# A change to a kernel

A Trainium2 kernel in raw Bass. Each change is traced through the code before it is run; then its result is given, and at the end why.

## The inputs

From the reference program:

~~~python
kernel_name = 'mk_flamingo_gated_d2_seqx_r4_3ed9f8'
~~~

The reference program's inputs, by name, type and shape:

~~~text
x: float32 [4, 512, 256]
ctx_1024: float32 [4, 1601, 256]
mask_1x1xSxS2_ik0: int32 [1, 1, 512, 1601]
g_xattn: float32 [2]
g_ffn: float32 [2]
L0_xattn_Wq: float32 [256, 1024]
L0_xattn_Wk: float32 [256, 1024]
L0_xattn_Wv: float32 [256, 1024]
L0_xattn_Wo: float32 [1024, 256]
L0_ffn_qw: float32 [256, 256]
L0_ffn_qb: float32 [256]
L0_ffn_kw: float32 [256, 64]
L0_ffn_kb: float32 [64]
L0_ffn_vw: float32 [256, 64]
L0_ffn_vb: float32 [64]
L0_ffn_ow: float32 [256, 256]
L0_ffn_ob: float32 [256]
L0_ffn_gate_w: float32 [256, 8]
L0_ffn_w1: float32 [8, 256, 512]
L0_ffn_w2: float32 [8, 512, 256]
L0_ffn_norm1_w: float32 [256]
L0_ffn_norm2_w: float32 [256]
L1_xattn_w_out: float32 [256, 256]
L1_xattn_b_out: float32 [256]
L1_ffn_W_qkv: float32 [256, 768]
L1_ffn_b_qkv: float32 [768]
L1_ffn_W_gate: float32 [256, 8]
L1_ffn_b_gate: float32 [8]
L1_ffn_W_experts: float32 [8, 256, 256]
L1_ffn_b_experts: float32 [8, 256]
~~~

## The kernel

This version passes the check below. Parts that the changes do not touch are left out, as marked.

~~~python
import math
import numpy as np
import concourse.bass as bass
from concourse import mybir
from contextlib import ExitStack
B, S, D = 4, 512, 256
CTX = 1601
HEADS = 16
WIDE = 64
SLIM = 16
KV_HEADS = 4
EXPERTS, FFN = 8, 512
CAPACITY = int(1.25 * B * S * 2 / EXPERTS)
P = 128
BANK = 512
QT = S // P
FT = D // P
LN_EPS, RMS_EPS = 1e-5, 1e-6
MASKED = -1e20
GROUP = 4
PAD = P // GROUP
PAIRS = HEADS // 2
CTX_TILE = 124
CTX_TILES = [(k, min(CTX_TILE, CTX - k)) for k in range(0, CTX, CTX_TILE)]
CHUNK = 401
CTX_CHUNKS = [400 * c for c in range(4)]
MASKED_SECOND = CTX - 2 * CHUNK
SELF_TILES = [(k, P) for k in range(0, S, P)]
NKT = len(CTX_TILES)
GROUPS = HEADS // GROUP
RING = 3
SLOTTED = EXPERTS * CAPACITY
TOKENS = CAPACITY // P
HALF = CAPACITY // 2
HOP = 0.2
SLACK = 0.0
AHEAD = 0.3
F32, BF16, I32 = mybir.dt.float32, mybir.dt.bfloat16, mybir.dt.int32
ALU, ACT, AX = mybir.AluOpType, mybir.ActivationFunctionType, mybir.AxisListType
C_IDENT, C_TIE, C_EARLIER, C_STRIP, C_SCATTER = 0, P, P + EXPERTS, 2 * P + EXPERTS, (2 + GROUPS) * P + EXPERTS
C_BASE = C_SCATTER + GROUP * SLIM
C_SPARE = C_BASE + EXPERTS
C_ALL = C_SPARE + QT
STRIP = np.array([PAD * h + 1 + d for h in range(GROUP) for d in range(SLIM)])
KV_MAJOR = np.array([[(GROUP * kv + j) * SLIM + d for kv in range(KV_HEADS) for d in range(SLIM)] for j in range(GROUPS)])
HEAD_MAJOR = np.arange(D).reshape(GROUPS, GROUP * SLIM)
def lay_out(inputs):
    def a(name):
        return np.asarray(inputs[name])
    def tiles(w):
        return np.ascontiguousarray(w.reshape(-1, P, w.shape[-1]).transpose(1, 0, 2))
    def in_strips(w, places):
        out = np.zeros((w.shape[0], len(places), P), w.dtype)
        for g, place in enumerate(places):
            out[:, g, STRIP] = w[:, place]
        return out.reshape(w.shape[0], -1)
    def padded(w, places):
        out = np.zeros((len(places), P, w.shape[-1]), w.dtype)
        for g, place in enumerate(places):
            out[g, STRIP - 1] = w[place]
        return np.ascontiguousarray(out.transpose(1, 0, 2))
# ... lines 62 to 71 left out
    pair = np.stack([a("L0_xattn_Wq"), a("L0_xattn_Wk"), a("L0_xattn_Wv")])
    pair = pair.reshape(3, FT, P, PAIRS, P)
    pair = pair.transpose(3, 2, 0, 1, 4).reshape(PAIRS, P, 3, D)
    ctx = a("ctx_1024")
    ctx_v = np.ones((B, GROUPS, CTX, GROUP, PAD), np.float32)
# ... lines 77 to 82 left out
    arrays = {
# ... lines 84 to 87 left out
        "w_pair": np.ascontiguousarray(pair), "L0_xattn_Wo": a("L0_xattn_Wo"),
        "gqa_w": tiles(np.concatenate([in_strips(a("L0_ffn_qw"), KV_MAJOR), in_strips(kw, alone), a("L0_ffn_vw")], 1)),
        "ow": padded(a("L0_ffn_ow"), KV_MAJOR), "w_out": padded(a("L1_xattn_w_out").T, HEAD_MAJOR),
        "gate0": tiles(a("L0_ffn_gate_w")), "gate1": tiles(a("L1_ffn_W_gate")),
        "w1": np.stack([tiles(w) for w in a("L0_ffn_w1")]),
        "w2": np.stack([tiles(w) for w in a("L0_ffn_w2")]),
        "wqkv": tiles(np.concatenate([in_strips(wqkv[:, :D], HEAD_MAJOR), in_strips(wqkv[:, D:2 * D], HEAD_MAJOR),
                                      wqkv[:, 2 * D:]], 1)),
        "we": np.ascontiguousarray(a("L1_ffn_W_experts").reshape(EXPERTS, FT, P, D).transpose(2, 0, 1, 3)),
# ... lines 97 to 106 left out
class Slots:
    def __init__(self, count):
        self.free, self.turn = [()] * count, 0
    def take(self):
        i = self.turn % len(self.free)
        self.turn += 1
        return i
class Step:
    def __init__(self, pe=0.0, use=(), slots=0, needs=(), name=None, early=0.0, mark=None, late=0.0):
        self.pe, self.use, self.slots, self.needs, self.name = pe, use, slots, needs, name
        self.early, self.mark, self.late = early, mark, late
class Pace:
    def __init__(self):
        self.pe = 0.0
        self.lane = {"ve": 0.0, "sc": 0.0, "po": 0.0}
        self.ring = [0.0] * RING
        self.done, self.picked = {}, []
    def start(self, step):
        if any(unit not in self.done for unit in step.needs):
            return None
        at = max([self.pe] + [self.done[unit] for unit in step.needs]) if step.pe else max(
            [0.0] + [self.done[unit] for unit in step.needs])
        if step.slots:
            at = max(at, sorted(self.ring)[step.slots - 1])
        return at
    def wish(self, step):
        at = self.start(step)
        if at is not None and step.slots and step.use:
            at = max(at, self.lane[step.use[0][0]] - step.pe - AHEAD)
        return at
    def accept(self, step):
        at = self.start(step)
        end = at + step.pe
        if step.pe:
            self.pe = end
        last, marked = end, end
        self.picked = sorted(range(RING), key=lambda i: self.ring[i])[:step.slots]
        for i, (lane, time) in enumerate(step.use):
            ready = last + HOP - (step.early if i == 0 else 0.0) if i == 0 or lane != step.use[i - 1][0] else last
            last = self.lane[lane] = max(self.lane[lane], ready) + time
            if i < step.slots:
                self.ring[self.picked[i]] = last + HOP
            if step.mark is None or i <= step.mark:
                marked = last + HOP
        if not step.use:
            for i in self.picked:
                self.ring[i] = end + HOP
        if step.name:
            self.done[step.name] = marked + step.late
            self.done[step.name + ("all",)] = last + HOP + step.late
class Stream:
    def __init__(self, items, total, lead=0.0):
        self.items, self.total, self.lead, self.done = items, total, lead, 0.0
        self.step = next(items, None)
    def take(self, pace):
        pace.accept(self.step)
        self.done += max(self.step.pe, 0.05)
        self.step = next(self.items, None)
    def progress(self):
        return self.done / self.total - self.lead
def weave(streams, needed, pace):
    while any(s.step for s in needed):
        ready = [(pace.wish(s.step), s) for s in streams if s.step]
        ready = [(at, s) for at, s in ready if at is not None]
        first = max(min(at for at, s in ready), pace.pe)
        min((s for at, s in ready if at <= first + SLACK), key=Stream.progress).take(pace)
COUNTS = {
    "setup": (0, 1, 2, 11),
    "mask_keys": (0, 0, 2, 0), "mask_rows": (0, 0, 1, 0),
    "ln": (0, 1, 14, 0), "turn": (1, 1, 0, 0),
    "kproj": (1, 1, 1, 0), "qproj": (1, 1, 1, 0), "vproj": (1, 1, 0, 0),
    "maxa": (1, 0, 1, 0), "nega": (0, 0, 1, 0), "rowa": (1, 1, 0, 0),
    "scorea": (1, 1, 0, 1), "pva": (1, 0, 0, 0), "taila": (0, 1, 0, 0), "suma": (1, 0, 5, 0),
    "outa": (1, 0, 1, 0),
    "ones": (0, 0, 0, 1),
    "projq": (1, 2, 2, 0), "projk": (1, 1, 1, 0), "projqk": (1, 2, 2, 0), "v2": (1, 0, 1, 0), "v4": (1, 0, 1, 0),
    "strip": (1, 1, 1, 0), "cast_k": (0, 0, 0, 1),
    "maxb": (1, 0, 1, 0), "max3": (1, 0, 1, 0), "negb": (0, 0, 1, 0), "rowb": (1, 0, 1, 0),
    "scoreb": (2, 2, 0, 0), "pvb": (1, 0, 0, 0), "tailb": (0, 1, 4, 0),
    "outb": (1, 0, 2, 0), "rms1": (0, 1, 10, 0), "gate2": (1, 1, 25, 0), "ranks": (1, 0, 24, 0),
    "turn_e": (1, 1, 0, 0), "up": (1, 1, 0, 0), "down": (1, 0, 1, 0), "mix": (0, 0, 8, 0), "rms2": (0, 1, 14, 0),
    "gate4": (1, 1, 19, 0), "turn_comb": (1, 1, 0, 0), "bias4": (1, 0, 1, 0), "expert4": (1, 0, 4, 0),
}
LANES = ("tensor", "scalar", "vector", "pool")
def counted(unit):
    t, s, v, p = COUNTS[unit[0]] if unit[0] in COUNTS else (0, 0, 0, 0)
    if unit[0] == "scorea" and unit[3] == 0:
        p = 0
    if unit[0] in ("kproj", "vproj") and unit[3] == 1:
        s = 2
    return t, s, v, p
def landing(unit):
    k = unit[0]
    if k in ("load_pair", "load_wo", "load_up", "load_down", "load_rows", "store_rows"):
        return f"{k}{unit[-1] % 2}", 1
    if k in ("load_k", "load_v"):
        return f"{k}{unit[2] % 2}", {"load_k": 1, "load_v": 2}[k]
    if k in ("load_x", "gather"):
        return f"{k}{unit[1]}", {"load_x": 1, "gather": 2 * QT}[k]
    fixed = {"load_const": 3, "load_small": 10, "load_ctxT": 1, "mask_keys_in": 2, "mask_rows_in": 1, "load_gqa": 3,
             "clear": 3, "scatter": 2 * QT, "load_w4": 2, "load_we": 1, "store_x": 1}
    alike = {"mask_keys_in": "mask_in", "mask_rows_in": "mask_in"}
    return (alike.get(k, k), fixed[k]) if k in fixed else None
class Plan:
    def __init__(self):
        self.order = []
        self.bank, self.bank_free, self.second_free = {}, {}, {}
        self.slot, self.slot_free = {}, {}
        self.tile_free, self.sums_free = {}, {}
        build_order(self)
        self.begin, self.end, self.landed = {}, {}, {}
        total, sums = [0] * 4, {}
        for unit in self.order:
            for i, n in enumerate(counted(unit)):
                self.begin[LANES[i], unit] = total[i]
                total[i] += n
                self.end[LANES[i], unit] = total[i]
            how = landing(unit)
            if how:
                sums[how[0]] = sums.get(how[0], 0) + 16 * how[1]
                self.landed[unit] = (how[0], sums[how[0]])
        self.landings = sums
def build_order(plan):
    order, pace = plan.order, Pace()
    expo_a, expo_2, expo_3, expo_4 = Slots(3), Slots(2), Slots(2), Slots(2)
    slot_free = [()] * RING
    free = {n: () for n in ("outT_a", "outT2", "outT3", "outT4", "ctxT", "raw_a", "raw_b", "pv_a", "pv_b", "col_a",
                            "xnT_a", "xnT2", "xnT3", "xnT4", "chosen", "kB", "qB", "xn_a", "k2", "v2", "v4", "we", "neg2",
                            "neg3", "neg4", "b3", "b4")}
    pair_free, wo_free, k_free, va_free, neg_free = ([(), ()] for _ in range(5))
    k3_free, v3_free, k4_free = ([(), ()] for _ in range(3))
    def in_slot(unit, lane):
        i = pace.picked[0]
        plan.bank[unit], plan.bank_free[unit] = i, slot_free[i]
        slot_free[i] = ((lane, unit),)
        return unit
    def in_slots(unit, first, second):
        i, j = pace.picked
        plan.bank[unit], plan.bank_free[unit], plan.second_free[unit] = (i, j), slot_free[i], slot_free[j]
        slot_free[i], slot_free[j] = ((first, unit),), ((second, unit),)
        return unit
    def on(unit, *marks):
        plan.tile_free[unit] = tuple(marks)
        return unit
    def emit(*units):
        order.extend(units)
        return units[-1]
    def pair_at(b, p, n):
        at = b * PAIRS + p + n
        return (at // PAIRS, at % PAIRS) if 0 <= at < B * PAIRS else None
    def group_at(b, g, n):
        at = b * GROUPS + g + n
        return (at // GROUPS, at % GROUPS) if 0 <= at < B * GROUPS else None
    def wide_prep():
        for b in range(B):
            for p in range(PAIRS):
                s, before = p % 2, pair_at(b, p, -2)
                gate = (("pva", *before, NKT - 1),) if before else ()
                if p == 0:
                    yield Step(use=(("ve", 3.0),), needs=gate, name=("ln", 1, b), late=2.0)
                    emit(on(("ln", 1, b), *free["xn_a"]))
                    yield Step(2.0, (("sc", 1.05),), 1, (("ln", 1, b),), ("turn", 1, b))
                    turn = emit(on(in_slot(("turn", 1, b), "scalar"), *free["xnT_a"]))
                    free["xn_a"] = (("tensor", turn),)
                for c in range(2):
                    yield Step(2.75, (("sc", 0.85), ("ve", 1.0)), 1, gate)
                    emit(on(in_slot(("kproj", b, p, c), "scalar"), *k_free[s], *free["kB"]))
                yield Step(1.75, (("sc", 0.6), ("ve", 0.45)), 1, (("turn", 1, b),), ("qproj", b, p))
                unit = emit(on(in_slot(("qproj", b, p), "scalar"), *k_free[s], *free["qB"]))
                if p == PAIRS - 1:
                    free["xnT_a"] = (("tensor", unit),)
                for j in range(2):
                    yield Step(3.5, (("sc", 1.0 if j == 0 else 0.8),), 1, (), ("vproj", b, p, j))
                    unit = emit(on(in_slot(("vproj", b, p, j), "scalar"), *va_free[s]))
                    pair_free[s] = (("tensor", unit),)
                if p == PAIRS - 1:
                    free["ctxT"] = (("tensor", unit),)
                for q in range(QT):
                    for c in range(4):
                        yield Step(0.25, (("ve", 1.0),), 1, (("qproj", b, p),), ("maxa", b, p, q, c))
                        unit = emit(in_slot(("maxa", b, p, q, c), "vector"))
                free["kB"] = free["qB"] = (("tensor", unit),)
                yield Step(use=(("ve", 0.3),), needs=(unit,), name=("nega", b, p))
                emit(on(("nega", b, p), *free["col_a"]))
                yield Step(0.3, (("sc", 0.55),), 1, (("nega", b, p),), ("rowa", b, p))
                unit = emit(on(in_slot(("rowa", b, p), "scalar"), *neg_free[s]))
                free["col_a"] = (("tensor", unit),)
    def wide_main(b):
        for p in range(PAIRS):
            s, before, two_on = p % 2, pair_at(b, p, -1), pair_at(b, p, 2)
            yield Step(needs=(("rowa", b, p),))
            if p == PAIRS - 1 and b + 1 < B:
                emit(on(("load_ctxT", b + 1), *free["ctxT"]))
            if two_on:
                emit(on(("load_pair", *two_on), *pair_free[s]))
            summed = (("suma", *before),) if before else ()
            def values_of(k):
                unit = on(("pva", b, p, k), *pv_left)
                expo_a.free[plan.slot["scorea", b, p, k]] = (("tensor", unit), ("pool", ("scorea", b, p, max(k, 1))))
                return unit
            pv_left = free["pv_a"]
            for k in range(NKT + 1):
                if k < NKT:
                    unit = ("scorea", b, p, k)
                    yield Step(1.15, (("sc", 1.03),) + ((("po", 2.35),) if k else ()), 1,
                               summed if k == 2 else (), unit, mark=0)
                    in_slot(unit, "scalar")
                    i = expo_a.take()
                    plan.slot[unit], plan.slot_free[unit] = i, expo_a.free[i]
                    plan.sums_free[unit] = tuple(("tensor", u) for u in summed)
                    emit(unit)
                    if k == NKT - 1:
                        k_free[s] = neg_free[s] = (("tensor", unit),)
                if k:
                    unit = ("pva", b, p, k - 1)
                    yield Step(0.97, (("sc", 0.6),) if k == NKT else (), 0,
                               (("scorea", b, p, k - 1), ("vproj", b, p, 1)) + (summed if k == NKT else ()), unit)
                    emit(values_of(k - 1))
            va_free[s] = (("tensor", unit),)
            tail = emit(on(("taila", b, p), *free["raw_a"]))
            free["pv_a"] = (("scalar", tail),)
    def wide_output():
        for b in range(B):
            for p in range(PAIRS):
                two_on = pair_at(b, p, 2)
                if b == p == 0:
                    for other in range(2):
                        emit(on(("load_wo", 0, other)))
                yield Step(0.95, (("ve", 2.9),), 1, (("pva", b, p, NKT - 1), ("scorea", b, p, NKT - 1, "all")),
                           ("suma", b, p))
                unit = emit(on(in_slot(("suma", b, p), "vector"), *free["outT_a"]))
                free["raw_a"] = (("vector", unit),)
                yield Step(1.75, (("ve", 1.13),), 1, (("suma", b, p),), ("outa", b, p))
                unit = emit(in_slot(("outa", b, p), "vector"))
                free["outT_a"] = wo_free[p % 2] = (("tensor", unit),)
                if two_on:
                    emit(on(("load_wo", *two_on), *wo_free[p % 2]))
    def slim_maxima(blk, b, g):
# ... lines 345 to 351 left out
            yield Step(use=(("ve", 0.3),), needs=(unit,), name=("negb", b, g))
            last = emit(on(("negb", b, g), *free["neg3"]))
        else:
            made = ("projk", b) if blk == 2 else ("projqk", b, g)
            for q in range(QT):
                for hp in range(2):
                    last = ("maxb", blk, b, g, q, hp)
                    yield Step(0.28, (("ve", 1.23),), 1, (made,), last)
                    emit(on(in_slot(last, "vector"), *free[f"neg{blk}"]))
            if blk == 4:
                free["b4"] = (("tensor", last),)
        yield Step(0.35, (("ve", 0.7),), 1, (last,), ("rowb", blk, b, g))
        unit = emit(in_slot(("rowb", blk, b, g), "vector"))
        free[f"neg{blk}"] = (("tensor", unit),)
    def slim_main(blk, b, g):
        tiles = NKT if blk == 3 else QT
        expo = {2: expo_2, 3: expo_3, 4: expo_4}[blk]
        pv, raw, outT = "pv_a" if blk == 3 else "pv_b", "raw_a" if blk == 3 else "raw_b", f"outT{blk}"
        pv_left, out_left = free[pv], free[outT]
        valued = {2: (("v2", b),), 3: (), 4: (("v4", b),)}[blk]
        for k in range(tiles + 1):
            if k < tiles:
                unit = ("scoreb", blk, b, g, k)
                yield Step(1.95 if blk == 3 else 1.0, (("sc", 1.02), ("sc", 1.02)), 2, (("rowb", blk, b, g),), unit,
                           early=0.43 if blk == 3 else 0.0)
                in_slots(unit, "scalar_first", "scalar")
                i = expo.take()
                plan.slot[unit], plan.slot_free[unit] = i, expo.free[i]
                emit(unit)
                if k == tiles - 1 and blk != 2:
                    (k3_free if blk == 3 else k4_free)[g % 2] = (("tensor", unit),)
            if k:
                unit = ("pvb", blk, b, g, k - 1)
                yield Step(0.97, (("sc", 0.6), ("ve", 2.3)) if k == tiles else (), 0, (("scoreb", blk, b, g, k - 1),) + valued, unit)
                emit(on(unit, *pv_left))
                expo.free[plan.slot["scoreb", blk, b, g, k - 1]] = (("tensor", unit),)
        if blk == 3:
            v3_free[g % 2] = (("tensor", unit),)
        else:
            free[f"v{blk}"] = (("tensor", unit),)
        tail = emit(on(("tailb", blk, b, g), *free[raw], *out_left))
        free[pv], free[raw] = (("scalar", tail),), (("vector", tail),)
    def project_out(blk, b, *needs):
        yield Step(7.2 if blk != 4 else 2.2, (("ve", 2.3),), 1,
                   (("pvb", blk, b, GROUPS - 1, (NKT if blk == 3 else QT) - 1),) + needs, ("outb", blk, b))
        unit = emit(in_slot(("outb", blk, b), "vector"))
        free[f"outT{blk}"] = (("tensor", unit),)
    def norm_turned(blk, b, needs, *marks):
        yield Step(use=(("ve", 3.0),), needs=needs, name=("ln", blk, b), late=2.0)
        emit(on(("ln", blk, b), *marks))
        yield Step(2.0, (("sc", 1.05),), 1, (("ln", blk, b),), ("turn", blk, b))
        emit(on(in_slot(("turn", blk, b), "scalar"), *free[f"xnT{blk}"]))
    def two_made(b):
        if b == 0:
            emit(("ones", 2))
        yield from norm_turned(2, b, (("outa", b, PAIRS - 1),), ("dma", ("clear",)))
        for j in range(2):
            yield Step(3.5, (("sc", 1.2), ("ve", 0.85)), 1, (("turn", 2, b),), ("projq", b, j))
            emit(on(in_slot(("projq", b, j), "scalar"), *free["k2"]))
        yield Step(1.75, (("sc", 0.6), ("ve", 0.45)), 1, (("turn", 2, b),), ("projk", b))
        emit(on(in_slot(("projk", b), "scalar"), *free["k2"]))
        yield Step(0.8, (("ve", 0.5),), 1, (("turn", 2, b),), ("v2", b))
        emit(on(in_slot(("v2", b), "vector"), *free["v2"]))
        for g in range(GROUPS):
            yield from slim_maxima(2, b, g)
    def two_used(b):
        for g in range(GROUPS):
            yield from slim_main(2, b, g)
        free["k2"] = (("tensor", ("scoreb", 2, b, GROUPS - 1, QT - 1)),)
        yield from project_out(2, b)
        yield Step(use=(("ve", 4.0),), needs=(("outb", 2, b),), name=("rms1", b), late=2.0)
        emit(("rms1", b))
        yield Step(2.0, (("sc", 1.05),), 1, (("rms1", b),), ("turn", 20, b))
        emit(on(in_slot(("turn", 20, b), "scalar"), ("tensor", ("v2", b))))
        yield Step(2.0, (("sc", 1.5), ("ve", 8.0)), 1, (("turn", 20, b),), ("gate2", b))
        gate = emit(on(in_slot(("gate2", b), "scalar"), *free["chosen"]))
        free["xnT2"] = (("tensor", gate),)
        yield Step(0.6, (("ve", 6.0),), 1, (("gate2", b),), ("ranks", b))
        unit = emit(in_slot(("ranks", b), "vector"))
        free["chosen"] = (("tensor", unit),)
        emit(("scatter", b))
    def experts_fill(wide_done):
        hidden_free, xT_free = [wide_done] * 2, [wide_done] * 2
        out_free = [wide_done] * 2
        def turned(e):
            for f in range(FT):
                yield Step(1.3, (("sc", 0.7),), 1, (), ("turn_e", e, f))
                unit = emit(on(in_slot(("turn_e", e, f), "scalar"), *xT_free[e % 2]))
                if f == 1 and e + 2 < EXPERTS:
                    emit(on(("load_rows", e + 2), ("tensor", unit)))
        def risen(e):
            for m in range(FFN // P):
                yield Step(2.2, (("sc", 0.75),), 1, (("turn_e", e, 1),), ("up", e, m))
                unit = emit(on(in_slot(("up", e, m), "scalar"), *hidden_free[e % 2]))
                if m == FFN // P - 1:
                    xT_free[e % 2] = (("tensor", unit),)
                    if e + 2 < EXPERTS:
                        emit(on(("load_up", e + 2), ("tensor", unit)))
        def fallen(e):
            for j in range(2):
                yield Step(5.2 if j == 0 else 3.5, (("ve", 0.8),), 1, (("up", e, FFN // P - 1),))
                unit = emit(on(in_slot(("down", e, j), "vector"), *out_free[e % 2]))
                if j:
                    hidden_free[e % 2] = (("tensor", unit),)
                    store = emit(on(("store_rows", e), ("vector", unit)))
                    out_free[e % 2] = (("dma", store),)
                    if e + 2 < EXPERTS:
                        emit(on(("load_down", e + 2), ("tensor", unit)))
        yield from turned(0)
        yield from turned(1)
        yield from risen(0)
        for e in range(EXPERTS):
            if e + 1 < EXPERTS:
                yield from risen(e + 1)
            if e + 2 < EXPERTS:
                yield from turned(e + 2)
            yield from fallen(e)
        for i in range(2):
            expo_3.free[i] = (("tensor", unit_of_last_down),)
    unit_of_last_down = ("down", EXPERTS - 1, 1)
    def masks_fill(slim_done):
        emit(on(("mask_keys_in",), *slim_done))
        yield Step(use=(("ve", 4.0),), name=("mask_keys",), late=15.0)
        unit = emit(("mask_keys",))
        emit(on(("mask_rows_in",), ("vector", unit)))
        yield Step(use=(("ve", 4.0),), needs=(unit,), name=("mask_rows",))
        unit = emit(("mask_rows",))
        for s in range(2):
            k3_free[s] = v3_free[s] = (("vector", unit),)
        free["b3"] = slim_done
        free["xnT3"] = slim_done
        for g in range(2):
            load_keys(0, g)
    def load_keys(b, g):
        emit(on(("load_k", b, g), *k3_free[g % 2]), on(("load_v", b, g), *v3_free[g % 2]))
    def mixes():
        for b in range(B):
            yield Step(use=(("ve", 4.2),), needs=(("max3", 0, 0, b, 0, 0),) if b else (), name=("mix", b), late=3.0)
            emit(("mix", b))
            yield Step(use=(("ve", 6.5),), needs=(("mix", b),), name=("rms2", b), late=2.0)
            emit(("rms2", b))
        emit(on(("load_w4",), *mixed))
    def three_made():
        for b in range(B):
            for g in range(GROUPS):
                s, before = g % 2, group_at(b, g, -2)
                gate = (("pvb", 3, *before, NKT - 1),) if before else ()
                if g == 0:
                    yield from norm_turned(3, b, gate + (("rms2", b),), *([("tensor", ("turn", 3, b - 1))] if b else []))
                yield Step(0.5, (("sc", 0.6), ("ve", 0.45)), 1, gate + (("turn", 3, b),), ("strip", b, g))
                cast = on(("cast_k", b, g), *free["b3"])
                strip = emit(cast, on(in_slot(("strip", b, g), "scalar"), *k3_free[s], *free["b3"]))
                if g == GROUPS - 1:
                    free["xnT3"] = (("tensor", strip),)
                yield from slim_maxima(3, b, g)
    def three_used(b):
        for g in range(GROUPS):
            two_on = group_at(b, g, 2)
            yield from slim_main(3, b, g)
            if two_on:
                load_keys(*two_on)
        yield from project_out(3, b, *((("turn", 3, b + 1),) if b + 1 < B else ()))
    def four_made(b):
        if b == 0:
            emit(on(("ones", 4), *free["v4"]))
        emit(on(("load_we", b, 0), *free["we"]))
        yield from norm_turned(4, b, (("outb", 3, b),))
        for g in range(GROUPS):
            before = group_at(b, g, -2)
            yield Step(3.5, (("sc", 1.2), ("ve", 0.85)), 1,
                       (("turn", 4, b),) + ((("scoreb", 4, *before, QT - 1),) if before else ()), ("projqk", b, g))
            emit(on(in_slot(("projqk", b, g), "scalar"), *k4_free[g % 2], *free["b4"]))
            yield from slim_maxima(4, b, g)
    def four_used(b):
        yield Step(3.5, (("ve", 1.2),), 1, (("turn", 4, b),), ("v4", b))
        emit(on(in_slot(("v4", b), "vector"), *free["v4"]))
        for g in range(GROUPS):
            yield from slim_main(4, b, g)
        yield from project_out(4, b, ("expert4", b, EXPERTS - 1))
        emit(("store_x", b))
    def four_experts(b):
        yield Step(2.0, (("ve", 6.0),), 1, (("turn", 4, b),), ("gate4", b))
        emit(in_slot(("gate4", b), "vector"))
        yield Step(0.5, (("sc", 0.5),), 1, (("gate4", b),), ("turn_comb", b))
        unit = emit(on(in_slot(("turn_comb", b), "scalar"), *free["raw_b"]))
        free["raw_b"] = (("tensor", ("bias4", b)),)
        yield Step(0.8, (("ve", 1.1),), 1, (unit,), ("bias4", b))
        emit(in_slot(("bias4", b), "vector"))
        for e in range(EXPERTS):
            yield Step(3.5, (("ve", 1.95),), 1, (("bias4", b),), ("expert4", b, e))
            unit = emit(in_slot(("expert4", b, e), "vector"))
            if e == EXPERTS // 2 - 1:
                emit(on(("load_we", b, 1), ("tensor", unit)))
        free["we"] = (("tensor", unit),)
        free["xnT4"] = (("tensor", unit), ("tensor", ("projqk", b, GROUPS - 1)), ("tensor", ("v4", b)))
    emit(("load_const",), ("load_x", 0), ("load_ctxT", 0), ("load_pair", 0, 0), ("load_pair", 0, 1), ("setup",),
         ("load_small",), ("load_gqa",), ("load_x", 1), ("clear",), ("load_x", 2), ("load_x", 3))
    made, output = Stream(wide_prep(), 190.0, 0.125), Stream(wide_output(), 22.0, 0.125)
    for b in range(B + 1):
        made.done = output.done = 0.0
        needed = [Stream(wide_main(b), 222.0)] if b < B else [output]
        if b:
            needed += [Stream(two_made(b - 1), 18.0, 0.1), Stream(two_used(b - 1), 50.0)]
        if b == B:
            wide_done = (("tensor", ("outa", B - 1, PAIRS - 1)),)
            emit(*(on((f"load_{n}", e), *wide_done) for e in range(2) for n in ("up", "down")))
        weave([made, output] + needed, needed, pace)
    slim_done = (("tensor", ("gate2", B - 1)),)
    emit(*(on(("load_rows", e), *wide_done) for e in range(2)))
    fill = [Stream(experts_fill(wide_done), 156.0), Stream(masks_fill(slim_done), 1.0)]
    weave(fill, fill, pace)
    emit(*(on(("gather", b), ("tensor", unit_of_last_down)) for b in range(B)))
    mixed = (("vector", ("mix", B - 1)),)
    for s in range(2):
        k4_free[s] = expo_4.free[s] = mixed
    free["v4"] = free["we"] = free["b4"] = mixed
    free["xnT4"] = (("vector", ("rms2", B - 1)),)
    mixing, made = Stream(mixes(), 1.0, 9.0), Stream(three_made(), 62.0, 0.25)
    for b in range(B + 1):
        made.done = 0.0
        needed = [Stream(three_used(b), 160.0)] if b < B else []
        if b == 0:
            needed.append(mixing)
        else:
            needed += [Stream(four_made(b - 1), 30.0, 0.1), Stream(four_used(b - 1), 45.0), Stream(four_experts(b - 1), 32.0)]
        weave([mixing, made] + needed, needed, pace)
class Past:
    def __init__(self, engine):
        self.engine, self.passed = engine, {}
    def wait_ge(self, sem, value):
        if value > self.passed.get(sem.name, 0):
            self.passed[sem.name] = value
            self.engine.wait_ge(sem, value)
def blocks(tile):
    return tile[:, :].rearrange("p (b r) -> p b r", r=32)
def flamingo(nc, t, out):
    plan = Plan()
    order, bank_of, slot_of = plan.order, plan.bank, plan.slot
    ctx = ExitStack()
    with ctx:
        def sb(name, shape, dt=F32):
            return ctx.enter_context(nc.sbuf_tensor(name, shape, dt))
        x_all = sb("x", [P, B, QT, D])
        src = sb("src", [P, B, QT, D])
# ... lines 596 to 641 left out
        ring_t = ctx.enter_context(nc.psum_tensor("ring", [P, RING, 2 * BANK], F32))
        pv_t = ctx.enter_context(nc.psum_tensor("pv", [P, 2, BANK], F32))
        pv_a, pv_b = pv_t[:, 0, :], pv_t[:, 1, :]
        def part(area, first, *dims):
            ap = area[:, first:first + math.prod(dims)]
            if len(dims) == 2:
                return ap.rearrange("p (a b) -> p a b", a=dims[0])
            return ap if len(dims) == 1 else ap.rearrange("p (a b c) -> p a b c", a=dims[0], b=dims[1])
        def half(area, first, *dims):
            ap = area[:, first:first + (math.prod(dims) + 1) // 2].bitcast(BF16)[:, 0:math.prod(dims)]
            return ap if len(dims) == 1 else ap.rearrange("p (a b) -> p a b", a=dims[0])
# ... lines 653 to 707 left out
        padded = nc.dram_tensor("padded_x", [SLOTTED + 2 * B * S, D], F32, kind="Internal").ap()
        answers = nc.dram_tensor("expert_rows", [SLOTTED, D], F32, kind="Internal").ap()
        full, tail_rows = NKT - 1, CTX_TILES[-1][1]
        done = {"tensor": ctx.enter_context(nc.semaphore("tensor_done")),
                "scalar": ctx.enter_context(nc.semaphore("scalar_done")),
                "vector": ctx.enter_context(nc.semaphore("vector_done")),
                "pool": ctx.enter_context(nc.semaphore("pool_done"))}
        landed = {name: ctx.enter_context(nc.semaphore("landed_" + name)) for name in plan.landings}
        tensor_done, scalar_done, vector_done, pool_done = (done[n] for n in LANES)
        def at(lane, *unit):
            if lane.endswith("_first"):
                lane = lane[:-6]
                return done[lane], plan.begin[lane, unit] + 1
            if lane == "dma":
                name, value = plan.landed[unit]
                return landed[name], value
            return done[lane], plan.end[lane, unit]
        def key_rows(ap):
            return (ap[0:full * CTX_TILE].rearrange("(k p) n -> p k n", p=CTX_TILE), ap[full * CTX_TILE:CTX])
        def keys_place(blk, g):
            if blk == 3:
                return kq_3[:, (g % 2) * (CTX + S):(g % 2) * (CTX + S) + CTX]
            if blk == 2:
                return kq_2[:, GROUPS * S:(GROUPS + 1) * S]
            return kq_4[:, (g % 2) * 2 * S + S:(g % 2) * 2 * S + 2 * S]
        def queries_place(blk, g):
            if blk == 3:
                return kq_3[:, (g % 2) * (CTX + S) + CTX:(g % 2 + 1) * (CTX + S)]
            if blk == 2:
                return kq_2[:, g * S:(g + 1) * S]
            return kq_4[:, (g % 2) * 2 * S:(g % 2) * 2 * S + S]
        def keys_low(blk):
            return {2: kq_2b[:, GROUPS * S:(GROUPS + 1) * S], 3: kq_3b[:, 0:CTX], 4: kq_4b[:, S:2 * S]}[blk]
        def queries_low(blk, g):
            return {2: kq_2b[:, g * S:(g + 1) * S], 3: kq_3b[:, CTX:CTX + S], 4: kq_4b[:, 0:S]}[blk]
        def wide_view(ap):
            return ap.unsqueeze(2).to_broadcast([P, QT, EXPERTS])
        def row_view(ap):
            return ap.unsqueeze(1).to_broadcast([P, QT, D])
        def pair_weights(p):
            return w_pair[:, p % 2, :, :].rearrange("p a (f n) -> p a f n", f=FT)
        def tiles_of(blk):
            return CTX_TILES if blk == 3 else SELF_TILES
        def value_columns(blk, g, k, kn, h):
            if blk == 3:
                return v_3[0:kn, g % 2, k, h * PAD:(h + 1) * PAD]
            return v_2[0:kn, k, h, :] if blk == 2 else v_4[0:kn, k, GROUP * g + h, :]
        def exps_first(unit):
            return GROUP * (slot_of[unit] + (2 if unit[1] == 4 else 0))
        def exps_tile(blk, b, g, k, h):
            return (exps_2 if blk == 2 else exps_34)[:, exps_first(("scoreb", blk, b, g, k)) + h, :]
        def maxima_done(blk, b, g):
            return at("vector", "negb", b, g) if blk == 3 else at("vector", "maxb", blk, b, g, QT - 1, 1)
        def slot_tile(unit):
            return ring_t[:, bank_of[unit], :]
        def head_bank(unit, h):
            return ring_t[:, bank_of[unit][h // 2], (h % 2) * BANK:(h % 2 + 1) * BANK]
        block = ctx.enter_context(nc.Block())
        @block.sync
        def _(sp):
            past = Past(sp)
            for unit in order:
# ... lines 770 to 801 left out
                elif kind == "load_gqa":
                    sp.dma_start(gqa_w, t["gqa_w"]).then_inc(done_sem, 16)
                    sp.dma_start(w_out2, t["ow"]).then_inc(done_sem, 16)
                    sp.dma_start(w_out3, t["w_out"]).then_inc(done_sem, 16)
                elif kind == "clear":
                    past.wait_ge(*at("pool", "setup"))
                    zeros = src[:, :, :, :].rearrange("p b q n -> p (b q n)")
# ... lines 809 to 847 left out
                elif kind == "store_x":
                    b, = a
                    past.wait_ge(*at("vector", "outb", 4, b))
                    sp.dma_start(out[b].rearrange("(q p) n -> p q n", p=P), x_all[:, b, :, :]).then_inc(done_sem, 16)
            past.wait_ge(*at("dma", "store_x", B - 1))
        @block.tensor
        def _(pe):
            past = Past(pe)
            past.wait_ge(*at("vector", "setup"))
            for unit in order:
# ... lines 858 to 861 left out
                if unit in bank_of:
                    for lane, other in plan.bank_free[unit]:
                        past.wait_ge(*at(lane, *other))
                    slot = slot_tile(unit) if kind != "scoreb" else None
                if kind == "turn":
                    blk, b = a
# ... lines 868 to 938 left out
                elif kind == "suma":
# ... lines 940 to 944 left out
                    last.then_inc(tensor_done, 1)
                elif kind == "outa":
                    b, p = a
                    past.wait_ge(*at("vector", "suma", b, p))
# ... lines 949 to 1018 left out
                elif kind == "rowb":
# ... lines 1020 to 1023 left out
                    last.then_inc(tensor_done, 1)
                elif kind == "scoreb":
                    blk, b, g, k = a
                    k0, kn = tiles_of(blk)[k]
# ... lines 1028 to 1050 left out
                elif kind == "pvb":
# ... lines 1052 to 1058 left out
                    for lane, other in plan.tile_free[unit]:
                        past.wait_ge(*at(lane, *other))
                    past.wait_ge(*at("scalar", "scoreb", blk, b, g, k))
                    for h in range(GROUP):
                        last = pe.matmul(pv_of[blk][PAD * h:PAD * h + PAD, :], value_columns(blk, g, k, kn, h),
                                         exps_tile(blk, b, g, k, h)[0:kn, :], start=k == 0, stop=k == len(tiles_of(blk)) - 1)
                    last.then_inc(tensor_done, 1)
                elif kind == "outb":
                    blk, b = a
                    past.wait_ge(*at("vector", "tailb", blk, b, GROUPS - 1))
                    past.wait_ge(*at("dma", "load_gqa"))
                    for q in range(QT):
# ... lines 1071 to 1078 left out
                    last.then_inc(tensor_done, 1)
                elif kind in ("gate2", "gate4"):
                    b, = a
                    past.wait_ge(*at("dma", "load_small"))
                    past.wait_ge(*at("scalar", "turn", 20 if kind == "gate2" else 4, b))
                    weights, xnT = (gate_w0, xnT_2) if kind == "gate2" else (gate_w1, xnT_of[4])
                    for q in range(QT):
                        place = slot[:, q * EXPERTS:(q + 1) * EXPERTS]
# ... lines 1087 to 1089 left out
                elif kind == "turn_e":
# ... lines 1091 to 1094 left out
                    last.then_inc(tensor_done, 1)
                elif kind == "up":
                    e, m = a
                    past.wait_ge(*at("dma", "load_up", e))
# ... lines 1099 to 1104 left out
                elif kind == "ranks":
                    b, = a
                    past.wait_ge(*at("vector", "gate2", b))
                    for q in range(QT):
                        ranks_q = slot[:, q * EXPERTS:(q + 1) * EXPERTS]
# ... lines 1110 to 1113 left out
                    last.then_inc(tensor_done, 1)
                elif kind == "down":
                    e, j = a
                    past.wait_ge(*at("dma", "load_down", e))
                    past.wait_ge(*at("scalar", "up", e, FFN // P - 1))
                    for n, i in enumerate(range(3 * j, 3 if j == 0 else TOKENS)):
                        for m in range(FFN // P):
# ... lines 1121 to 1145 left out
        def _(sc):
            past = Past(sc)
            for unit in order:
# ... lines 1149 to 1151 left out
                n = plan.begin["scalar", unit]
                slot = slot_tile(unit) if unit in bank_of and kind != "scoreb" else None
                if kind == "setup":
                    past.wait_ge(*at("dma", "load_const"))
# ... lines 1156 to 1165 left out
                for lane, other in plan.tile_free.get(unit, ()):
                    past.wait_ge(*at(lane, *other))
                if kind in ("scorea", "scoreb"):
                    for lane, other in plan.slot_free[unit]:
                        past.wait_ge(*at(lane, *other))
                if kind not in ("taila", "tailb", "scoreb"):
                    past.wait_ge(*at("tensor", *unit))
                if kind == "turn":
# ... lines 1174 to 1250 left out
        def _(po):
            past = Past(po)
            alone = 0
            for unit in order:
                kind, a = unit[0], unit[1:]
                if kind == "scatter":
                    b, = a
                    past.wait_ge(*at("vector", "ranks", b))
                    past.wait_ge(*at("dma", "clear"))
                    for q in range(QT):
                        for k in range(2):
# ... lines 1262 to 1319 left out
        def _(ve):
            past = Past(ve)
            junk_used = 0
            def after(count):
                past.wait_ge(vector_done, count)
# ... lines 1325 to 1346 left out
            def root_input(n, src, scale, eps):
                after(n)
                ve.tensor_scalar(rstd[:, :], src, scale, eps, ALU.mult, ALU.add).then_inc(vector_done, 1)
                after(n + 1)
                ve.reciprocal(rstd[:, :], rstd[:, :]).then_inc(vector_done, 1)
            def square_sums(n, xn_b):
                after(n)
                for q in range(QT):
                    half = (q % 2) * D
                    if q == 2:
                        after(n + 2)
                    ve.tensor_tensor_reduce(out=rest[:, half:half + D], in0=xn_b[:, q, :], in1=xn_b[:, q, :], scale=1.0,
                                            scalar=0.0, op0=ALU.mult, op1=ALU.add,
                                            accum_out=rstd[:, q:q + 1]).then_inc(vector_done, 1)
            for unit in order:
# ... lines 1362 to 1365 left out
                slot = slot_tile(unit) if unit in bank_of and kind != "scoreb" else None
# ... lines 1367 to 1496 left out
                elif kind == "outa":
                    b, p = a
                    past.wait_ge(*(at("vector", "outa", b, p - 1) if p else at("vector", "ln", 1, b)))
                    past.wait_ge(*at("tensor", *unit))
                    x_flat = x_all[:, b, :, :].rearrange("p q n -> p (q n)")
# ... lines 1502 to 1690 left out
def kernel(**inputs):
    import concourse.bacc as bacc
    from concourse.bass_utils import run_bass_kernel_spmd
    nc = bacc.Bacc("TRN2", target_bir_lowering=False, num_devices=1)
    arrays = {"in_" + n: v for n, v in lay_out(inputs).items()}
    t = {n[3:]: nc.dram_tensor(n, v.shape, mybir.dt.from_np(v.dtype), kind="ExternalInput").ap()
         for n, v in arrays.items()}
    out = nc.dram_tensor("out_x", (B, S, D), F32, kind="ExternalOutput").ap()
    flamingo(nc, t, out)
    r = run_bass_kernel_spmd(nc, [arrays], core_ids=[0])
    return r.results[0]["out_x"]
~~~

## The check

Each version is built for the chip and then run in the instruction-level simulator with its race detector on. The run must end, and the outputs must be finite and agree with the reference within bounds. A version can fail by a data race, a semaphore race, a deadlock, NaN or inf, wrong values, a read of memory that it has not written, or a refusal by the build. The simulator fills memory that was never written with NaN and refuses most reads of bytes that still belong to an earlier tile.

## Change 1, to the kernel above

~~~diff
--- before.py
+++ after.py
@@ -3,6 +3,7 @@
 import concourse.bass as bass
 from concourse import mybir
 from contextlib import ExitStack
+from itertools import product
 B, S, D = 4, 512, 256
 CTX = 1601
 HEADS = 16
@@ -33,8 +34,16 @@
 TOKENS = CAPACITY // P
 HALF = CAPACITY // 2
 HOP = 0.2
-SLACK = 0.0
+SLACK = 0.1
 AHEAD = 0.3
+MADE_1 = 0.3
+OUT_1 = 0.125
+MADE_2 = -0.5
+USED_2 = -0.8
+MADE_3 = 0.75
+MADE_4 = -0.2
+USED_4 = -0.6
+EXPERTS_4 = -0.9
 F32, BF16, I32 = mybir.dt.float32, mybir.dt.bfloat16, mybir.dt.int32
 ALU, ACT, AX = mybir.AluOpType, mybir.ActivationFunctionType, mybir.AxisListType
 C_IDENT, C_TIE, C_EARLIER, C_STRIP, C_SCATTER = 0, P, P + EXPERTS, 2 * P + EXPERTS, (2 + GROUPS) * P + EXPERTS
@@ -155,17 +164,17 @@
             self.done[step.name] = marked + step.late
             self.done[step.name + ("all",)] = last + HOP + step.late
 class Stream:
-    def __init__(self, items, total, lead=0.0):
-        self.items, self.total, self.lead, self.done = items, total, lead, 0.0
+    def __init__(self, items, each, lead=0.0):
+        self.items, self.each, self.lead, self.done = items, each, lead, 0.0
         self.step = next(items, None)
     def take(self, pace):
         pace.accept(self.step)
         self.done += max(self.step.pe, 0.05)
         self.step = next(self.items, None)
     def progress(self):
-        return self.done / self.total - self.lead
-def weave(streams, needed, pace):
-    while any(s.step for s in needed):
+        return self.done / self.each - self.lead
+def weave(streams, pace):
+    while any(s.step for s in streams):
         ready = [(pace.wish(s.step), s) for s in streams if s.step]
         ready = [(at, s) for at, s in ready if at is not None]
         first = max(min(at for at, s in ready), pace.pe)
@@ -257,6 +266,9 @@
     def group_at(b, g, n):
         at = b * GROUPS + g + n
         return (at // GROUPS, at % GROUPS) if 0 <= at < B * GROUPS else None
+    def each_batch(items):
+        for b in range(B):
+            yield from items(b)
     def wide_prep():
         for b in range(B):
             for p in range(PAIRS):
@@ -291,8 +303,8 @@
                 yield Step(0.3, (("sc", 0.55),), 1, (("nega", b, p),), ("rowa", b, p))
                 unit = emit(on(in_slot(("rowa", b, p), "scalar"), *neg_free[s]))
                 free["col_a"] = (("tensor", unit),)
-    def wide_main(b):
-        for p in range(PAIRS):
+    def wide_main():
+        for b, p in product(range(B), range(PAIRS)):
             s, before, two_on = p % 2, pair_at(b, p, -1), pair_at(b, p, 2)
             yield Step(needs=(("rowa", b, p),))
             if p == PAIRS - 1 and b + 1 < B:
@@ -367,7 +379,7 @@
         tiles = NKT if blk == 3 else QT
         expo = {2: expo_2, 3: expo_3, 4: expo_4}[blk]
         pv, raw, outT = "pv_a" if blk == 3 else "pv_b", "raw_a" if blk == 3 else "raw_b", f"outT{blk}"
-        pv_left, out_left = free[pv], free[outT]
+        pv_left = free[pv]
         valued = {2: (("v2", b),), 3: (), 4: (("v4", b),)}[blk]
         for k in range(tiles + 1):
             if k < tiles:
@@ -382,14 +394,15 @@
                     (k3_free if blk == 3 else k4_free)[g % 2] = (("tensor", unit),)
             if k:
                 unit = ("pvb", blk, b, g, k - 1)
-                yield Step(0.97, (("sc", 0.6), ("ve", 2.3)) if k == tiles else (), 0, (("scoreb", blk, b, g, k - 1),) + valued, unit)
+                yield Step(0.97, (("sc", 0.6), ("ve", 2.3)) if k == tiles else (), 0, (("scoreb", blk, b, g, k - 1),) + valued +
+                           ((("outb", 3, b - 1),) if blk == 3 and b and k == tiles and g == 0 else ()), unit)
                 emit(on(unit, *pv_left))
                 expo.free[plan.slot["scoreb", blk, b, g, k - 1]] = (("tensor", unit),)
         if blk == 3:
             v3_free[g % 2] = (("tensor", unit),)
         else:
             free[f"v{blk}"] = (("tensor", unit),)
-        tail = emit(on(("tailb", blk, b, g), *free[raw], *out_left))
+        tail = emit(on(("tailb", blk, b, g), *free[raw], *free[outT]))
         free[pv], free[raw] = (("scalar", tail),), (("vector", tail),)
     def project_out(blk, b, *needs):
         yield Step(7.2 if blk != 4 else 2.2, (("ve", 2.3),), 1,
@@ -404,7 +417,7 @@
     def two_made(b):
         if b == 0:
             emit(("ones", 2))
-        yield from norm_turned(2, b, (("outa", b, PAIRS - 1),), ("dma", ("clear",)))
+        yield from norm_turned(2, b, (("outa", b, PAIRS - 1),) + ((("gate2", b - 1),) if b else ()), ("dma", ("clear",)))
         for j in range(2):
             yield Step(3.5, (("sc", 1.2), ("ve", 0.85)), 1, (("turn", 2, b),), ("projq", b, j))
             emit(on(in_slot(("projq", b, j), "scalar"), *free["k2"]))
@@ -510,12 +523,12 @@
             yield from slim_main(3, b, g)
             if two_on:
                 load_keys(*two_on)
-        yield from project_out(3, b, *((("turn", 3, b + 1),) if b + 1 < B else ()))
     def four_made(b):
         if b == 0:
             emit(on(("ones", 4), *free["v4"]))
+        yield from project_out(3, b, *((("turn", 3, b + 1),) if b + 1 < B else ()))
+        yield from norm_turned(4, b, (("outb", 3, b),) + ((("outb", 4, b - 1),) if b else ()))
         emit(on(("load_we", b, 0), *free["we"]))
-        yield from norm_turned(4, b, (("outb", 3, b),))
         for g in range(GROUPS):
             before = group_at(b, g, -2)
             yield Step(3.5, (("sc", 1.2), ("ve", 0.85)), 1,
@@ -546,35 +559,22 @@
         free["xnT4"] = (("tensor", unit), ("tensor", ("projqk", b, GROUPS - 1)), ("tensor", ("v4", b)))
     emit(("load_const",), ("load_x", 0), ("load_ctxT", 0), ("load_pair", 0, 0), ("load_pair", 0, 1), ("setup",),
          ("load_small",), ("load_gqa",), ("load_x", 1), ("clear",), ("load_x", 2), ("load_x", 3))
-    made, output = Stream(wide_prep(), 190.0, 0.125), Stream(wide_output(), 22.0, 0.125)
-    for b in range(B + 1):
-        made.done = output.done = 0.0
-        needed = [Stream(wide_main(b), 222.0)] if b < B else [output]
-        if b:
-            needed += [Stream(two_made(b - 1), 18.0, 0.1), Stream(two_used(b - 1), 50.0)]
-        if b == B:
-            wide_done = (("tensor", ("outa", B - 1, PAIRS - 1)),)
-            emit(*(on((f"load_{n}", e), *wide_done) for e in range(2) for n in ("up", "down")))
-        weave([made, output] + needed, needed, pace)
+    wide_done = (("tensor", ("outa", B - 1, PAIRS - 1)),)
+    weave([Stream(wide_main(), 220.9), Stream(wide_prep(), 150.9, MADE_1), Stream(wide_output(), 21.6, OUT_1),
+           Stream(each_batch(two_made), 21.9, MADE_2), Stream(each_batch(two_used), 43.4, USED_2)], pace)
+    emit(*(on((f"load_{n}", e), *wide_done) for e in range(2) for n in ("up", "down")))
     slim_done = (("tensor", ("gate2", B - 1)),)
     emit(*(on(("load_rows", e), *wide_done) for e in range(2)))
-    fill = [Stream(experts_fill(wide_done), 156.0), Stream(masks_fill(slim_done), 1.0)]
-    weave(fill, fill, pace)
+    weave([Stream(experts_fill(wide_done), 156.0), Stream(masks_fill(slim_done), 1.0)], pace)
     emit(*(on(("gather", b), ("tensor", unit_of_last_down)) for b in range(B)))
     mixed = (("vector", ("mix", B - 1)),)
     for s in range(2):
         k4_free[s] = expo_4.free[s] = mixed
     free["v4"] = free["we"] = free["b4"] = mixed
     free["xnT4"] = (("vector", ("rms2", B - 1)),)
-    mixing, made = Stream(mixes(), 1.0, 9.0), Stream(three_made(), 62.0, 0.25)
-    for b in range(B + 1):
-        made.done = 0.0
-        needed = [Stream(three_used(b), 160.0)] if b < B else []
-        if b == 0:
-            needed.append(mixing)
-        else:
-            needed += [Stream(four_made(b - 1), 30.0, 0.1), Stream(four_used(b - 1), 45.0), Stream(four_experts(b - 1), 32.0)]
-        weave([mixing, made] + needed, needed, pace)
+    weave([Stream(mixes(), 1.0, 9.0), Stream(each_batch(three_used), 151.8), Stream(three_made(), 59.4, MADE_3),
+           Stream(each_batch(four_made), 33.6, MADE_4), Stream(each_batch(four_used), 37.2, USED_4),
+           Stream(each_batch(four_experts), 31.3, EXPERTS_4)], pace)
 class Past:
     def __init__(self, engine):
         self.engine, self.passed = engine, {}
~~~

### Trace

1. Hunks in order.
 - `product` import. `SLACK` goes from 0.0 to 0.1, with new lead constants. Schedule only.
 - `Stream`/`weave`: `needed` goes; one weave runs until every stream is empty.
 - `each_batch`, and `wide_main` over `product(range(B), range(PAIRS))`: the batch boundary goes. Touches `ctxT`, pair weights, ring slots, `pv_a`.
 - `slim_main`: `free[outT]` is read at the tail, and the last `pvb` of block 3 (g == 0) needs `outb 3, b-1`. Touches `outT3`.
 - `two_made`: `ln 2, b` needs `gate2, b-1`. Touches `xnT2`, `k2`, `v2`.
 - `project_out(3, b)` moves from `three_used` to `four_made`. `ln 4, b` needs `outb 4, b-1`. `load_we` goes after the turn. Touches `outT3`, `xnT4`, `we`.
 - Driver: the per-batch weaves become one weave for the first phase and one for the last. Streams are built earlier, and `load_up`/`load_down` are emitted later.

2. Mechanics of emission. `Stream.__init__` runs `self.step = next(items, None)`, so code before a generator's first `yield` is emitted at construction. `take` first accepts the step, then `next` runs the emissions that follow it. A name in `pace.done` therefore implies that its unit is already in `order`. Each engine walks `order` in sequence.

3. First weave, construction. `wide_main` stops at `Step(needs=(("rowa", 0, 0),))`. `wide_prep` stops at `ln 1, 0`. `wide_output` emits two `load_wo`. `two_made(0)` emits `("ones", 2)` with no marks. `two_used(0)` reads `free["pv_b"] = ()`. The `ones` now precedes all of wide batch 0 on the pool, but it was unmarked before as well. Nothing printed holds it back.

4. Does block 2 of batch b+1 overwrite batch b? `free["k2"]` is set before `project_out(2, b)`, and `gate2, b` comes later in `two_used`. The new need `("gate2", b - 1)` thus puts `ln 2`, `turn 2` and `projq` after `free["k2"]`, `free["v2"]` and `free["xnT2"]` are set. For b = 1, `turn 2` waits on tensor `gate2, 0`; for b = 3, on `gate2, 2`. Ordered.

5. `ctxT`: `load_ctxT, b+1` is emitted once `rowa b, 7` is done, and `free["ctxT"]` was set at `vproj b, 7`, earlier in the same prep stream. `kproj b+1, 0` waits on the landing. Its gate is `pva b, 6, 12`, as before the change. The mark holds the right unit.

6. `outT3`: `tailb 3, b, 0` is emitted after the last `pvb`, which now needs `outb 3, b-1`, so `free["outT3"]` names that `outb`. `outb 3, b` itself needs `turn 3, b+1`, whose `ln` is gated on `pvb 3, b, 2`. No cycle in the weave: `pvb 3, b+1, 0` needs `outb 3, b`, which needs `turn 3, b+1`, which needs only batch b.

7. `xnT4` and `we`: `outb 4, b-1` needs `expert4 b-1, 7`. In that take the generator sets `free["we"]` and `free["xnT4"]`. `turn 4, b` and the moved `load_we, b, 0` read them later. Closed by the new need on `ln 4`.

8. Last weave, construction, in list order. `mixes` stops at `mix, 0`. `three_used(0)` stops at its first `scoreb`. `three_made` stops at `ln 3, 0`, before any `cast_k`. `four_made(0)` has `if b == 0: emit(on(("ones", 4), *free["v4"]))` before its first yield, so `("ones", 4)` enters `order` here. At that time `free["v4"] = mixed = (("vector", ("mix", B - 1)),)`, that is, vector `mix, 3`. Before the change this stream was built in the pass b == 1, after `mixing` and `three_used(0)` had been exhausted.

9. Can a pool unit that waits on `mix, 3` sit safely at the head of the last phase? `COUNTS` gives `"ones": (0, 0, 0, 1)` and `"cast_k": (0, 0, 0, 1)`, both pool. `cast_k 0, 0` is emitted in `three_made` after `turn 3, 0`, hence after `ones 4` in the pool's walk. If `ones 4` waits in the pool's instruction stream, `cast_k 0, 0` cannot issue until `mix, 3` has finished on the vector engine.

10. Does `mix, 3` need `cast_k 0, 0`? `mixes` yields `mix` with `needs=(("max3", 0, 0, b, 0, 0),) if b else ()`. So `mix, 3` enters `order` only after `max3` of batch 0, group 0, index 3. `max3` counts (1, 0, 1, 0): one tensor and one vector instruction. On the vector engine, whose queue the Trainium skill (PSUM page) calls strict FIFO, that `max3` stands ahead of `mix, 3`. It reads what tensor `max3` wrote into its slot.

11. Does tensor `max3` need the cast? Its lines and part of `slim_maxima` are left out. The printed lines show `keys_low` with `3: kq_3b[:, 0:CTX]`, a single low-precision copy guarded by `b3`. `cast_k` and `strip` both take `*free["b3"]` immediately before `slim_maxima(3, b, g)`. A cast of the keys into `kq_3b` has no other evident reader than the maxima. `mix, 1` and `mix, 2` already stand behind `max3` in the same way.

12. The loop: pool `ones 4` waits for vector `mix, 3`. `mix, 3` is behind vector `max3 (0,0,3,0,0)`, which waits for tensor `max3`, which waits for pool `cast_k 0, 0`, which is behind pool `ones 4`. The planner does not see this, because `ones` is no `Step` and `cast_k` has no pool lane time, so `order` is built without complaint. The pool's lines for `ones` are left out. The mark is set by `on(...)`, and `cast_k` carries its marks to the pool in the same way. `load_we` was moved behind the turn, so the sync queue does not meet the same wait early; `ones` was not moved.

13. Remaining place: `turn_comb` sets `free["raw_b"]` to `bias4` before `bias4` is emitted, so a `tailb 4` woven between them makes the scalar engine wait for a later tensor unit. That depends on the schedule and existed before.

14. Weighing: steps 3 to 7 are ordered by the new needs and late reads of `free`. Step 12 is a cycle on every schedule, because construction puts `ones 4` first and `max3` must precede `mix, 3`. What is uncertain is the unseen pool wait and the unseen read of the cast keys. The forecast is a hang at the start of block 3.

Verdict before the run: it deadlocks (chance of passing: 27 in 100).

### Result

The version deadlocked.

~~~text
DeadlockException: Deadlock detected!
simulate(): machine quiescent with 10 timeline(s) still parked — deadlock:
  Core 0: DVE waits for PE, PE waits for PL, PL waits for DVE.
  Core 0: DVE is stuck at I-23149 (CustomDveAnt, kernel.py:1432): tensor_done (Sem100) is 2042 and must be >= 2043. PE I-8598 (Matmult, kernel.py:1004) would add 1, but comes 2 instructions after I-8596, where PE is stuck; 1581 more instructions would add to it.
  Core 0: PE is stuck at I-8596 (EventSemaphore, just before kernel.py:1004): pool_done (Sem103) is 396 and must be >= 398. PL I-20162 (Memset, kernel.py:1309) would add 1, but comes 1 instruction after I-20161, where PL is stuck; 16 more instructions would add to it.
  Core 0: PL is stuck at I-20161 (EventSemaphore, just before kernel.py:1309): vector_done (Sem102) is 1478 and must be >= 1556. DVE I-26085 (ISA, kernel.py:1432) would add 1, but comes 1 instruction after I-23149, where DVE is stuck; 1254 more instructions would add to it.
  Core 0: ACT is stuck at I-17287 (Activation, kernel.py:1160): vector_done (Sem102) is 1478 and must be >= 1506. DVE I-26085 (ISA, kernel.py:1432) would add 1, but comes 1 ins
~~~

## Trying a fix

Step 12 found this cycle. The pool, at 1478 of 1556 on vector_done, is held before the memset of `ones 4`. The tensor engine lacks pool_done 398 (now 396), the vector engine tensor_done 2043. The ACT line is cut. `ones 4` must enter `order` after block 3's first use.

~~~diff
--- before.py
+++ after.py
@@ -525,7 +525,7 @@
                 load_keys(*two_on)
     def four_made(b):
+        yield from project_out(3, b, *((("turn", 3, b + 1),) if b + 1 < B else ()))
         if b == 0:
             emit(on(("ones", 4), *free["v4"]))
-        yield from project_out(3, b, *((("turn", 3, b + 1),) if b + 1 < B else ()))
         yield from norm_turned(4, b, (("outb", 3, b),) + ((("outb", 4, b - 1),) if b else ()))
         emit(on(("load_we", b, 0), *free["we"]))
~~~

The emission now follows the take of `outb 3, 0`, which needs the last `pvb` of batch 0, so `cast_k 0, 0` and the maxima that gate `mix, 3` are already in `order`. `v4, 0` still comes later, behind `turn 4, 0`, and `free["v4"]` still holds `mixed`. No count changes. The hidden risk is step 13: a `tailb 4` woven between `turn_comb` and `bias4` could deadlock the rest of the phase. The first fault should be gone; the second depends on the schedule. Chance of passing: 73 in 100.

The patched version passed the check.

The run confirms that the cycle is gone; it was not made on a chip. "after block 3's first use" is imprecise: what counts is the place behind the casts on which the `max3` units before `mix, 3` depend. The patch cures the fault; all of the change stays except the early emission of `ones 4`. No run settles step 13: `turn_comb` naming an unemitted `bias4` remains a place to mend.

## Why change 1 failed

The rule comes from the code: each engine walks `order` in sequence and blocks at a wait, and what a generator emits before its first `yield` takes its place in `order` at construction. Before change 1, `four_made(0)` was built only in pass b == 1, after `three_used(0)` and `mixing` were exhausted. A chip would hang as well, since each wait needs an increment behind another blocked wait.

The trace in hindsight. The forecast was right, by the real cause. Steps 8 to 12 decided it, and they hold.

One clause of step 6 is false: `turn 3, b+1` does not need only batch b, since its `ln` also needs `rms2, b+1`. The conclusion of step 6 stands, because `rms2, b+1` needs only `mix, b+1`, which needs a `max3` of batch 0.

Steps 9, 11 and 12 rested on left-out lines: the pool's wait for `ones` and the tensor engine's wait for the cast keys. The message supports both, with the pool parked on vector_done just before a Memset and the tensor engine parked on pool_done. The place forecast in step 14, the start of block 3, also holds.

The doubt in step 13 is not shown by either run; the patched version leaves those lines alone and passed.

To carry over. When generators that emit before their first `yield` are all constructed up front, list what each emits at construction, and check whether any such unit waits on an engine that itself needs later work from the same in-order queue.
